# A change to a kernel

A Trainium2 kernel in Tile. Each change is traced through the code before it is run; then its result is given, and at the end why.

## The inputs

From the reference program:

~~~python
kernel_name = 'mk_perceiver_d1_seqx_r2_02f293'
~~~

The reference program's inputs, by name, type and shape:

~~~text
x: float32 [16, 64, 512]
ctx_768: float32 [16, 512, 384]
L0_xattn_Wq: float32 [512, 512]
L0_xattn_Wk: float32 [384, 512]
L0_xattn_Wv: float32 [384, 512]
L0_xattn_Wo: float32 [512, 512]
L0_xattn_bo: float32 [512]
L0_attn_Wq: float32 [512, 512]
L0_attn_Wk: float32 [512, 512]
L0_attn_Wv: float32 [512, 512]
L0_attn_Wf: float32 [16, 512]
L0_attn_Wg1: float32 [32, 512]
L0_attn_Wg2: float32 [512, 32]
L0_attn_ln_w: float32 [512]
L0_attn_Wo: float32 [512, 512]
L0_ffn_gate_w: float32 [512, 8]
L0_ffn_w1: float32 [8, 512, 2048]
L0_ffn_b1: float32 [8, 2048]
L0_ffn_w2: float32 [8, 2048, 512]
L0_ffn_b2: float32 [8, 512]
~~~

## The kernel

This version passes the check below. Parts that the changes do not touch are left out, as marked.

~~~python
import math
from contextlib import ExitStack
import concourse.bass as bass
import concourse.tile as tile
from concourse import mybir
from concourse.masks import make_identity, make_upper_triangular
from concourse._compat import with_exitstack
F32 = mybir.dt.float32
F32R = mybir.dt.float32r
I32 = mybir.dt.int32
U32 = mybir.dt.uint32
BF16 = mybir.dt.bfloat16
AF = mybir.ActivationFunctionType
ALU = mybir.AluOpType
AX = mybir.AxisListType
PSUM = bass.MemoryType.PSUM
DRAM = bass.MemoryType.DRAM
P = 128
NB, NQ, D = 16, 64, 512
NL, DC = 512, 384
NH, HD = 8, 64
T = NB * NQ
NT = T // P
KD = D // P
KC = DC // P
KL = NL // P
EPS = 1e-5
NE, NF = 8, 2048
CAPS = [336, 304, 288, 272, 264, 256, 256, 256]
NOVER = -(-(T - min(CAPS)) // P)
SE = T + P
RING = 17
RAW = 6
S4 = 23
S2 = 11
NPAD = 2
LEAD = 1
FAR = float(1 << 20)
def f32(ap):
    return ap.bitcast(F32)
@with_exitstack
def block(
    ctx: ExitStack,
    tc: tile.TileContext,
    x, ctxT, ctxN, wq, wk, wv, wo, bo,
    gq, gk, gv, wgf, wg2, lnw, go,
    gate, w1, w2, b12,
    out,
):
    nc = tc.nc
    const = ctx.enter_context(tc.tile_pool(name="const", bufs=1))
    dram = ctx.enter_context(tc.tile_pool(name="dram", bufs=1, space=DRAM))
    small = ctx.enter_context(tc.tile_pool(name="small", bufs=3))
    ident = const.tile([P, P], F32, tag="ident", name="ident")
    make_identity(nc, ident)
    mhalf = const.tile([P, 1], F32, tag="mhalf", name="mhalf")
    nc.gpsimd.memset(mhalf, -0.5)
    def lo_of(lo, src, hi, eng=None):
        (eng or nc.vector).tensor_tensor(lo, src, f32(hi), ALU.subtract)
    def mm3(ps, sh, sl, mh, ml, first, last):
        nc.tensor.matmul(ps, sh, mh, start=first, stop=False)
        nc.tensor.matmul(ps, sh, ml, start=False, stop=False)
        nc.tensor.matmul(ps, sl, mh, start=False, stop=last)
    def layernorm(dst, src, eps, key):
        st = small.tile([P, 6], F32, tag="ln_st", name=f"ln_st_{key}")
        nc.vector.bn_stats(st, src)
        mv = small.tile([P, 2], F32, tag="ln_mv", name=f"ln_mv_{key}")
        nc.vector.bn_aggr(mv, st)
        rs = small.tile([P, 1], F32, tag="ln_rs", name=f"ln_rs_{key}")
        nc.gpsimd.tensor_scalar(rs, mv[:, 1:2], eps, None, ALU.add)
        nc.gpsimd.tensor_tensor(rs, rs, mhalf, ALU.pow)
        nc.vector.tensor_scalar(dst, src, mv[:, 0:1], rs, ALU.subtract, ALU.mult)
    iotap = const.tile([P, 2], F32, tag="iotap", name="iotap")
    nc.gpsimd.iota(iotap, pattern=[[0, 2]], base=0, channel_multiplier=1, allow_small_or_imprecise_dtypes=True)
    iota8 = const.tile([P, NE], F32, tag="iota8", name="iota8")
    nc.gpsimd.iota(iota8, pattern=[[1, NE]], base=0, channel_multiplier=0, allow_small_or_imprecise_dtypes=True)
    estart = const.tile([P, NE], F32, tag="estart", name="estart")
    nc.gpsimd.tensor_scalar(estart, iota8, float(SE), None, ALU.mult)
    tri = const.tile([P, P], BF16, tag="tri", name="tri")
    make_upper_triangular(nc, tri, val=1.0, diag=False)
    ones = const.tile([P, P], BF16, tag="ones", name="ones")
    nc.gpsimd.memset(ones, 1.0)
    run = const.tile([P, NE], BF16, tag="run", name="run")
    nc.gpsimd.memset(run, 0.0)
    euler = const.tile([P, 1], F32, tag="euler", name="euler")
    nc.gpsimd.memset(euler, math.e)
    cap = const.tile([P, 64], F32, tag="cap", name="cap")
# ... lines 88 to 92 left out
    reset = const.tile([16, 2, 64], F32, tag="reset", name="reset")
    nc.gpsimd.memset(reset, 1.0)
    nc.gpsimd.memset(reset[:, :, 0:1], 0.0)
    lw = const.tile([P, KD], F32, tag="lw", name="lw")
    nc.sync.dma_start(lw, lnw)
    a_d = [dram.tile([4, P, KC, 512], F32, tag=f"a_d{g}", name=f"a_d{g}") for g in range(4)]
    xs_d = [dram.tile([P, 2, D], F32, tag=f"xs_d{t}", name=f"xs_d{t}") for t in range(NT)]
    x1_d = [dram.tile([P, D], F32, tag=f"x1_d{t}", name=f"x1_d{t}") for t in range(NT)]
    dc_d = [dram.tile([P, 16, 64], F32, tag=f"dc_d{t}", name=f"dc_d{t}") for t in range(NT)]
    g_d = [dram.tile([96, P], F32, tag=f"g_d{t}", name=f"g_d{t}") for t in range(NT)]
    f_d = [dram.tile([2, 16, 64], F32, tag=f"f_d{t}", name=f"f_d{t}") for t in range(NT)]
    xn_d = dram.tile([T, D], F32, tag="xn_d", name="xn_d")
    tab_d = dram.tile([NE * SE, 4], F32, tag="tab_d", name="tab_d")
    main = ctx.enter_context(ExitStack())
    ring = main.enter_context(tc.tile_pool(name="ring", bufs=RING))
    rawp = main.enter_context(tc.tile_pool(name="rawp", bufs=RAW))
    pool4 = main.enter_context(tc.tile_pool(name="pool4", bufs=S4))
    pool2 = main.enter_context(tc.tile_pool(name="pool2", bufs=S2))
    psum = main.enter_context(tc.tile_pool(name="psum", bufs=2, space=PSUM))
    def s4(shape, dt, name):
        return pool4.tile(shape, dt, tag="s4", name=name)
    def s2(shape, dt, name):
        return pool2.tile(shape, dt, tag="s2", name=name)
    def pst(shape, name):
        return psum.tile(shape, F32, tag="t", name=name, bufs=2)
    def psu(shape, name):
        return psum.tile(shape, F32, tag="u", name=name, bufs=2)
    def psw(shape, name):
        return psum.tile(shape, F32, tag="w", name=name, bufs=4)
    turn = [0]
    def split(hi, lo, raw, pool_share=0):
        nc.scalar.copy(hi, raw)
        turn[0] += 1
        on_pool = pool_share and turn[0] % pool_share == 0
        lo_of(lo, raw, hi, nc.gpsimd if on_pool else nc.vector)
    def stream(src, key, n=512, pool_share=0, scale=None):
        c = ring.tile([P, 2, 512], F32R, tag="ring", name=f"c_{key}")
        r = rawp.tile([P, 512], F32, tag="raw", name=f"r_{key}")
        nc.sync.dma_start(r[:, 0:n], src)
        if scale is not None:
            nc.vector.tensor_scalar(r[:, 0:n], r[:, 0:n], scale, None, ALU.mult)
        split(c[:, 0, 0:n], c[:, 1, 0:n], r[:, 0:n], pool_share)
        return c
    gw = const.tile([P, KD, NE], F32, tag="gw", name="gw")
    GT = 256
    NG = T // GT
    def normed(g):
        xs = [s4([P, KD, GT], F32R, f"pxs_{g}_{i}") for i in range(2)]
        for u in range(GT // P):
            t = g * (GT // P) + u
            xt = s2([P, D], F32, f"pxt_{t}")
            nc.sync.dma_start(xt, x[t * P:(t + 1) * P, :])
            layernorm(xt, xt, EPS, f"a{t}")
            pt = pst([P, KD, P], f"ppt_{t}")
            for k in range(KD):
                nc.tensor.transpose(pt[:, k, :], xt[:, k * P:(k + 1) * P], ident)
            cs = slice(u * P, (u + 1) * P)
            nc.scalar.copy(xs[0][:, :, cs], pt)
            lo_of(xs[1][:, :, cs], pt, xs[0][:, :, cs])
        return xs
    def queries(g, xs):
        qd = [s4([P, 4, GT], F32R, f"qd_{g}_{i}") for i in range(2)]
        ql = [s4([64, 4, GT], F32R, f"ql_{g}_{i}") for i in range(2)]
        for j in range(4):
            pq = psu([P, GT], f"pq_{g}_{j}")
            js = slice(j * P, (j + 1) * P)
            for k in range(KD):
                mm3(pq, wqc[k][:, 0, js], wqc[k][:, 1, js], xs[0][:, k, :], xs[1][:, k, :], k == 0, k == KD - 1)
            for u in range(2):
                i, h = j // 2, 2 * (j % 2) + u
                src = pq[64 * u:64 * u + 64, :]
                nc.scalar.mul(qd[i][0:64, h, :], src, 0.125)
                nc.scalar.mul(qd[i][64:128, h, :], src, 0.125)
                nc.vector.scalar_tensor_tensor(
                    ql[i][:, h, :], src, 0.125, f32(qd[i][0:64, h, :]), ALU.mult, ALU.subtract)
        return qd, ql
    def fold(g, qd, ql, chunks=range(KC)):
        nb = GT // NQ
        for c in chunks:
            st = [s4([P, 2, NH, NQ], F32, f"ast_{g}_{c}_{i}") for i in range(2)]
            cs = slice(c * P, (c + 1) * P)
            for h in range(0, NH, 2):
                pa = psw([P, 2, nb, NQ], f"pa_{g}_{c}_{h}")
                for u in range(2):
                    pf = pa[:, u].rearrange("p b q -> p (b q)")
                    i, hh = (h + u) // 4, (h + u) % 4
                    nc.tensor.matmul(pf, stk[h + u][:, cs], qd[i][:, hh, :], start=True, stop=False)
                    nc.tensor.matmul(pf, stk[h + u][0:64, cs], ql[i][:, hh, :], start=False, stop=True)
                for i in range(2):
                    dst = st[i][:, :, h:h + 2, :].rearrange("p b h q -> p h b q")
                    src = pa[:, :, 2 * i:2 * i + 2, :]
                    if i or h == 0:
                        nc.vector.tensor_copy(dst, src)
                    else:
                        nc.scalar.copy(dst, src)
            for i in range(2):
                nc.sync.dma_start(
                    a_d[g][2 * i:2 * i + 2, :, c, :].rearrange("b p f -> p b f"),
                    st[i].rearrange("p b h q -> p b (h q)"))
    xs = [normed(0)]
    wqc = [stream(wq[:, k, :], f"wq{k}") for k in range(KD)]
    stk = []
    for h in range(NH):
        r = rawp.tile([P, 512], F32, tag="raw", name=f"rawk_{h}")
        nc.sync.dma_start(r[:, 0:DC], wk[:, h, :])
        if h % 2 == 0:
            pair = s4([P, 2, DC], F32R, f"stk_{h}")
        w = pair[:, h % 2, :]
        nc.scalar.copy(w, r[:, 0:DC])
        lo_of(w[64:128, :], r[64:128, 0:DC], w[64:128, :])
        stk.append(w)
    qq = []
    for g in range(NG):
        if g + 1 < NG:
            xs.append(normed(g + 1))
        qq.append(queries(g, xs[g]))
        if g > 0:
            fold(g - 1, *qq[g - 1])
    def load(b):
        aa, tt = [], []
        for c in range(KC):
            aa.append(stream(a_d[b // 4][b % 4, :, c, :], f"a{b}_{c}"))
            tt.append(stream(ctxT[b, :, c, :], f"t{b}_{c}"))
        nn = [stream(ctxN[b, :, l, :], f"n{b}_{l}", DC, 1) for l in range(KL)]
        return aa, tt, nn
    def resident(src, n, tag):
        ws = []
        for i in range(n):
            w = s4([P, 2, 512], F32R, f"{tag}_{i}")
            r = rawp.tile([P, 512], F32, tag="raw", name=f"raw_{tag}_{i}")
            nc.sync.dma_start(r, src[:, i, :])
            split(w[:, 0, :], w[:, 1, :], r)
            ws.append(w)
        return ws
    def scores(b, hp, aa, tt):
        pss = psu([P, NL], f"s_{b}_{hp}")
        hs = slice(hp * P, (hp + 1) * P)
        for c in range(KC):
            mm3(pss, aa[c][:, 0, hs], aa[c][:, 1, hs], tt[c][:, 0, :], tt[c][:, 1, :], c == 0, c == KC - 1)
        nm = small.tile([P, 1], F32, tag="nm", name=f"nm_{b}_{hp}")
        nc.vector.tensor_reduce(nm, pss, AX.X, ALU.max, negate=True)
        p = s2([P, NL], F32, f"p_{b}_{hp}")
        sm = small.tile([P, 1], F32, tag="sm", name=f"sm_{b}_{hp}")
        nc.scalar.activation(p, pss, AF.Exp, bias=nm, accum_out=sm)
        ri = small.tile([P, 1], F32, tag="ri", name=f"ri_{b}_{hp}")
        nc.vector.reciprocal(ri, sm)
        nc.vector.tensor_scalar(p, p, ri, None, ALU.mult)
        return p
    def transp(b, hp, p, pt):
        pp = pst([P, KL, P], f"t_{b}_{hp}")
        for l in range(KL):
            nc.tensor.transpose(pp[:, l, :], p[:, l * P:(l + 1) * P], ident)
        hs = slice(hp * P, (hp + 1) * P)
        for i in range(2):
            ls = slice(2 * i, 2 * i + 2)
            nc.scalar.copy(pt[i][0][:, :, hs], pp[:, ls, :])
            lo_of(pt[i][1][:, :, hs], pp[:, ls, :], pt[i][0][:, :, hs])
    def ctx_av(b, c, nn, pt, o):
        po = psw([P, NH, NQ], f"o_{b}_{c}")
        pf = po.rearrange("p h q -> p (h q)")
        cs = slice(c * P, (c + 1) * P)
        for l in range(KL):
            mm3(pf, nn[l][:, 0, cs], nn[l][:, 1, cs], pt[l // 2][0][:, l % 2, :], pt[l // 2][1][:, l % 2, :], l == 0, l == KL - 1)
        nc.scalar.copy(o[0][:, :, b % 2, :], po)
        lo_of(o[1][:, :, b % 2, :], po, o[0][:, :, b % 2, :])
    def value_fold(t, oo):
        at = s4([P, 2, KD, P], F32R, f"at_{t}")
# ... lines 260 to 288 left out
    def spread(t, xn):
        pt = pst([P, KD, P], f"tx1_{t}")
        for k in range(KD):
            nc.tensor.transpose(pt[:, k, :], xn[:, k * P:(k + 1) * P], ident)
        xs = s4([P, 2, KD, P], F32R, f"xs_{t}")
        nc.scalar.copy(xs[:, 0], pt)
        lo_of(xs[:, 1], pt, xs[:, 0])
        nc.sync.dma_start(xs_d[t], f32(xs).rearrange("p i k q -> p i (k q)"))
        return xs
    def decays(t, xs):
# ... lines 299 to 301 left out
        g1 = small.tile([96, P], F32R, tag="g1", name=f"g1_{t}", bufs=2)
# ... lines 303 to 306 left out
        az = small.tile([16, P], F32, tag="az", name=f"az_{t}", bufs=2)
        nc.scalar.activation(az, pf[32:48, :], AF.Abs)
        nc.scalar.activation(az, az, AF.Exp, scale=-1.0)
        nc.scalar.activation(az, az, AF.Ln, bias=1.0)
        nc.vector.scalar_tensor_tensor(az, pf[32:48, :], 0.0, az, ALU.min, ALU.subtract)
        fc = small.tile([16, P], F32, tag="fc", name=f"fc_{t}", bufs=2)
# ... lines 313 to 319 left out
    def decay_matrix(t, fc, fb):
        pft = psw([P, 16], f"pft_{t}")
        nc.tensor.transpose(pft, fc, ident[0:16, 0:16])
        fs = small.tile([P, 16], F32, tag="fs", name=f"fs_{t}")
        nc.vector.tensor_copy(fs, pft)
        nc.vector.tensor_tensor(fb, fb, fs.unsqueeze(2).to_broadcast([P, 16, 64]), ALU.subtract)
        nc.gpsimd.tensor_tensor(fb, fb, cap.unsqueeze(1).to_broadcast([P, 16, 64]), ALU.add)
        nc.scalar.activation(fb, fb, AF.Exp)
        nc.sync.dma_start(dc_d[t], fb)
    nxt = load(0)
    wgs = const.tile([P, 2, KD, 48], F32R, tag="wgs", name="wgs")
    rg = rawp.tile([P, KD, 48], F32, tag="raw", name="raw_wg")
# ... lines 332 to 334 left out
    todo = []
    def later(when, fn):
        todo.append((when, fn))
    def due(when):
        for item in [i for i in todo if i[0] <= when]:
            todo.remove(item)
            item[1]()
    def finish(t, b, oo):
        box = {}
        def put(key, fn):
            def go():
                box[key] = fn()
            return go
        later((b, 1), put("at", lambda: value_fold(t, oo)))
        later((b, 2), put("xn", lambda: project(t, box["at"])))
        later((b, 3), put("xs", lambda: spread(t, box["xn"])))
        later((b + 1, 0), put("f", lambda: decays(t, box["xs"])))
        later((b + 1, 2), put("d", lambda: decay_matrix(t, *box["f"])))
    box = {}
    puts = []
    def sparse_tiles(i, *names):
        for nm in names:
            z = s4([P, 8, 2, 64], F32, f"{nm}{i}")
            nc.vector.memset(z, 0.0)
            pads[nm, i] = z
    def halves(t):
        return [(b, slice(64 * b, 64 * b + 64)) for b in range(2)]
    def front(t):
        def pad(n):
            return pads[n, t % NPAD]
        def fetch():
            xs = s4([P, 2, KD, P], F32R, f"gxs_{t}")
            nc.gpsimd.dma_start(xs.rearrange("p i k q -> p i (k q)"), xs_d[t])
            g1 = small.tile([96, P], F32R, tag="g1", name=f"gg1_{t}", bufs=2)
            nc.gpsimd.dma_start(g1, g_d[t])
            box["xs", t] = xs
            box["g1", t] = g1
        def dense(name):
            xs = box["xs", t]
            pm = psw([P, D], f"p{name}_{t}")
            for k in range(KD):
                w = glw[name][k]
                mm3(pm, xs[:, 0, k, :], xs[:, 1, k, :], w[:, 0, :], w[:, 1, :], k == 0, k == KD - 1)
            return pm
        def keys():
            pk = dense("gk")
            ks = s2([P, D], F32, f"ks_{t}")
            nc.scalar.activation(ks, pk, AF.Silu)
            k2 = s2([P, D], F32, f"k2_{t}")
            nc.vector.tensor_tensor(k2, ks, ks, ALU.mult)
            ss = small.tile([P, 16], F32, tag="ss", name=f"ss_{t}")
            nc.vector.tensor_reduce(ss, k2.rearrange("p (h e) -> p h e", h=16), AX.X, ALU.add)
            nc.vector.tensor_scalar(ss, ss, 1e-24, None, ALU.max)
            nc.gpsimd.tensor_tensor(ss, ss, mhalf.to_broadcast([P, 16]), ALU.pow)
            kp = pad("kp")
            kv = ks.rearrange("p (h e) -> p h e", h=16)
            for b, bs in halves(t):
                nc.vector.tensor_tensor(
                    kp[bs, :, b, :].rearrange("p j (h e) -> p j h e", h=2),
                    kv[bs].rearrange("p (j h) e -> p j h e", h=2),
                    ss[bs].rearrange("p (j h) -> p j h", h=2).unsqueeze(3).to_broadcast([64, 8, 2, 32]), ALU.mult)
        def silu_rows(name, n):
            dst = pad(n)
            pm = dense(name)
            for b, bs in halves(t):
                nc.scalar.activation(dst[bs, :, b, :], pm[bs].rearrange("p (j e) -> p j e", j=8), AF.Silu)
        def gates():
            pg = psw([P, D], f"pg_{t}")
            nc.tensor.matmul(pg, box["g1", t], box["w2s"], start=True, stop=True)
            th = s2([P, 8, 2, 32], F32, f"gth_{t}")
            nc.scalar.activation(th.rearrange("p j h e -> p (j h e)"), pg, AF.Tanh, scale=0.5)
            box["th", t] = th
        return [fetch, keys, lambda: silu_rows("gq", "qp"), lambda: silu_rows("gv", "vp"), gates]
    def middle(t):
        def pad(n):
            return pads[n, t % (2 if n == "qt" else NPAD)]
        def fetch():
            dc = s4([P, 16, 64], F32, f"dc_{t}")
            nc.sync.dma_start(dc, dc_d[t])
            box["dc", t] = dc
        def turn_q():
            qp, qt = pad("qp"), pad("qt")
            for s in range(2):
                pt = pst([P, 4, P], f"tq_{t}_{s}")
                for j in range(4):
                    nc.tensor.transpose(pt[:, j, :], qp[:, 4 * s + j].rearrange("p b e -> p (b e)"), ident)
                for b in range(2):
                    for h in range(2):
                        rs = slice(64 * b + 32 * h, 64 * b + 32 * h + 32)
                        dst = qt[rs, 4 * s:4 * s + 4, h, :]
                        src = pt[rs, :, 64 * b:64 * b + 64]
                        if h:
                            nc.scalar.copy(dst, src)
                        else:
                            nc.vector.tensor_copy(dst, src)
        def turn_k():
            kp = pad("kp")
            kt = s4([P, 8, P], F32, f"kt_{t}")
            for s in range(2):
                pt = pst([P, 4, P], f"tk_{t}_{s}")
                for j in range(4):
                    nc.tensor.transpose(pt[:, j, :], kp[:, 4 * s + j].rearrange("p b e -> p (b e)"), ident)
                if s:
                    nc.vector.tensor_copy(kt[:, 4 * s:4 * s + 4, :], pt)
                else:
                    nc.scalar.copy(kt[:, 4 * s:4 * s + 4, :], pt)
            box["kt", t] = kt
        def weigh(s):
            kt, dc, qt = box["kt", t], box["dc", t], pad("qt")
            pss = psu([P, 4, P], f"ps_{t}_{s}")
            for j in range(4):
                i = 4 * s + j
                nc.tensor.matmul(pss[:, j, :], kt[:, i, :], qt[:, i].rearrange("p h t -> p (h t)"), start=True, stop=True)
            pa = s2([P, 4, P], F32, f"pa_{t}_{s}")
            nc.vector.tensor_tensor(pa, pss, dc[:, 8 * s:8 * s + 8, :].rearrange("p (j h) t -> p j (h t)", h=2), ALU.mult)
            box["pa", t, s] = pa
        def values(s):
            th, pa, vp = box["th", t], box["pa", t, s], pad("vp")
            if s == 0:
                box["o2", t] = s2([P, 8, 2, 32], F32, f"o2_{t}")
            o2 = box["o2", t]
            po = psu([P, 4, 2, 64], f"po_{t}_{s}")
            for j in range(4):
                i = 4 * s + j
                nc.tensor.matmul(po[:, j].rearrange("p b e -> p (b e)"), pa[:, j, :],
                                 vp[:, i].rearrange("p b e -> p (b e)"), start=True, stop=True)
            for b, bs in halves(t):
                for h in range(2):
                    nc.vector.scalar_tensor_tensor(
                        o2[bs, 4 * s:4 * s + 4, h, :], th[bs, 4 * s:4 * s + 4, h, :], 1.0,
                        po[64 * h:64 * h + 64, :, b, 32 * h:32 * h + 32], ALU.add, ALU.mult)
            if s:
                o = o2.rearrange("p j h e -> p (j h e)")
                layernorm(o, o, 4 * EPS, f"c{t}")
        return [fetch, turn_q, turn_k, lambda: (weigh(0), weigh(1)), lambda: (values(0), values(1))]
    def back(t):
        def turn_o():
            o = box["o2", t].rearrange("p j h e -> p (j h e)")
            pt = pst([P, KD, P], f"to_{t}")
            for k in range(KD):
                nc.tensor.transpose(pt[:, k, :], o[:, k * P:(k + 1) * P], ident)
            ot = s4([P, 2, KD, P], F32R, f"ot_{t}")
            nc.scalar.copy(ot[:, 0], pt)
            lo_of(ot[:, 1], pt, ot[:, 0])
            box["ot", t] = ot
            x1 = s2([P, D], F32, f"x1_{t}")
            nc.sync.dma_start(x1, x1_d[t])
            box["x1", t] = x1
        def close():
            ot, x1 = box["ot", t], box["x1", t]
            pw = psw([P, D], f"pw2_{t}")
            for k in range(KD):
                w = glw["go"][k]
                mm3(pw, ot[:, 0, k, :], ot[:, 1, k, :], w[:, 0, :], w[:, 1, :], k == 0, k == KD - 1)
            nc.vector.tensor_tensor(x1, pw, x1, ALU.add)
            nc.sync.dma_start(out[t * P:(t + 1) * P, :], x1)
            xe = s2([P, D], F32, f"xe_{t}")
            layernorm(xe, x1, EPS, f"d{t}")
            nc.sync.dma_start(xn_d[t * P:(t + 1) * P, :], xe)
            box["xe", t] = xe
        return [turn_o, close]
    def route(t):
        def turn_x():
            xe = box["xe", t]
            pt = pst([P, KD, P], f"tx_{t}")
            for k in range(KD):
                nc.tensor.transpose(pt[:, k, :], xe[:, k * P:(k + 1) * P], ident)
            xt = s2([P, KD, P], F32, f"xt_{t}")
            nc.scalar.copy(xt, pt)
            box["xt", t] = xt
        def choose():
            xt = box["xt", t]
            pl = psw([P, NE], f"pl_{t}")
            for k in range(KD):
                nc.tensor.matmul(pl, xt[:, k, :], gw[:, k, :], start=k == 0, stop=k == KD - 1)
            lg = small.tile([P, NE], F32, tag="lg", name=f"lg_{t}")
            nc.vector.tensor_copy(lg, pl)
            v8 = small.tile([P, 8], F32, tag="v8", name=f"v8_{t}")
            nc.vector.max(v8, lg)
            i8 = small.tile([P, 8], U32, tag="i8", name=f"i8_{t}")
            nc.vector.max_index(i8, v8, lg)
            ix = small.tile([P, 2], F32, tag="ix", name=f"ix_{t}")
            nc.vector.tensor_copy(ix, i8[:, 0:2])
            mk = small.tile([P, 2, NE], F32, tag="mk", name=f"mk_{t}")
            for i in range(2):
                nc.vector.tensor_scalar(mk[:, i, :], iota8, ix[:, i:i + 1], None, ALU.is_equal)
            ms = small.tile([P, NE], BF16, tag="ms", name=f"ms_{t}")
            nc.vector.tensor_tensor(ms, mk[:, 0, :], mk[:, 1, :], ALU.add)
            box["mk", t] = v8, mk, ms
        def place():
            v8, mk, ms = box["mk", t]
            pp = psw([P, NE], f"pp_{t}")
            nc.tensor.matmul(pp, tri, ms, start=True, stop=False)
            nc.tensor.matmul(pp, ones, run, start=False, stop=True)
            pb = small.tile([P, NE], F32, tag="pb", name=f"pb_{t}")
            nc.vector.tensor_tensor(pb, pp, estart, ALU.add)
            sl = small.tile([P, 2, NE], F32, tag="sl", name=f"sl_{t}")
            nc.vector.tensor_tensor(sl, mk, pb.unsqueeze(1).to_broadcast([P, 2, NE]), ALU.mult)
            sf = small.tile([P, 2], F32, tag="sf", name=f"sf_{t}")
            nc.vector.tensor_reduce(sf, sl, AX.X, ALU.add)
            si = small.tile([P, 2], I32, tag="si", name=f"si_{t}")
            nc.vector.tensor_copy(si, sf)
            nc.vector.tensor_tensor(run, run, ms, ALU.add)
            dv = small.tile([P, 1], F32, tag="dv", name=f"dv_{t}")
            nc.vector.tensor_tensor(dv, v8[:, 1:2], v8[:, 0:1], ALU.subtract)
            nc.gpsimd.tensor_tensor(dv, euler, dv, ALU.pow)
            rw = small.tile([P, 2, 4], F32, tag="rw", name=f"rw_{t}")
            nc.vector.tensor_scalar(rw[:, :, 0:2], iotap.unsqueeze(2).to_broadcast([P, 2, 2]), float(t * P), None, ALU.add)
            nc.vector.memset(rw[:, :, 3:4], 0.0)
            dn = small.tile([P, 1], F32, tag="dn", name=f"dn_{t}")
            nc.vector.tensor_scalar(dn, dv, 1.0, None, ALU.add)
            nc.vector.reciprocal(rw[:, 0, 2:3], dn)
            nc.vector.tensor_tensor(rw[:, 1, 2:3], dv, rw[:, 0, 2:3], ALU.mult)
            for i in range(2):
                put = nc.gpsimd.indirect_dma_start(
                    tab_d, bass.IndirectOffsetOnAxis(si[:, i:i + 1], 0), rw[:, i, :], None,
                    bounds_check=NE * SE - 1, oob_is_err=False)
                for other in puts:
                    tc.declare_no_dep(put.ins, other.ins, reason="no two choices share a slot")
                puts.append(put)
        return [turn_x, choose, place]
    def load_gla(n, src, scaled=False):
        glw[n] = [stream(src[:, k, :], f"{n}{k}", scale=lw[:, k:k + 1] if scaled else None) for k in range(KD)]
    def load_small():
        nc.sync.dma_start(gw, gate)
        tz = s2([P, NE * SE // P, 4], F32, "tz")
        nc.gpsimd.memset(tz, 0.0)
        nc.gpsimd.memset(tz[:, :, 1:2], FAR)
        nc.sync.dma_start(tab_d.rearrange("(p r) c -> p r c", p=P), tz)
    def load_gate():
        w2r = s2([96, D], F32, "w2r")
        for i in range(3):
            nc.sync.dma_start(w2r[32 * i:32 * i + 32, :], wg2)
        w2s = s2([96, D], F32R, "w2s")
        nc.scalar.copy(w2s, w2r)
        lo_of(w2s[32:64, :], w2r[32:64, :], w2s[32:64, :])
        box["w2s"] = w2s
    glw = {}
    pads = {}
    F = {t: front(t) for t in range(NT)}
    M = {t: middle(t) for t in range(NT)}
    B = {t: back(t) for t in range(NT)}
    R = {t: route(t) for t in range(NT)}
    for c in range(KC):
        later((0, c + 1), lambda c=c: fold(NG - 1, *qq[NG - 1], chunks=[c]))
    later((16, 0), lambda: sparse_tiles(0, "kp", "qp", "vp"))
    later((16, 0), F[0][0])
    later((16, 1), lambda: load_gla("gq", gq))
    later((16, 2), F[0][1])
    later((16, 3), lambda: load_gla("gv", gv))
    later((16, 3), F[0][2])
    for b in range(NB + 1):
        cur = None
        if b < NB:
            aa, tt, nn = nxt
            if b + 1 < NB:
                nxt = load(b + 1)
            pt = [[s4([P, 2, 512], F32R, f"pt_{b}_{l}_{i}") for i in range(2)] for l in range(2)]
            p = [None] * 4
            cur = (b, nn, pt, p)
        if b == 2:
            wvs = resident(wv, KC, "wvs")
            wos = resident(wo, KD, "wos")
        for hp in range(4):
            if cur is not None:
                p[hp] = scores(b, hp, aa, tt)
            if hp == 0 and prev is not None:
                transp(prev[0], 3, prev[3][3], prev[2])
                if prev[0] % 2 == 0:
                    oo = [[s4([P, NH, 2, NQ], F32R, f"oo_{b}_{c}_{i}") for i in range(2)] for c in range(KC)]
            due((b, hp))
            if hp > 0 and prev is not None:
                ctx_av(prev[0], hp - 1, prev[1], prev[2], oo[hp - 1])
            if hp > 0 and cur is not None:
                transp(b, hp - 1, p[hp - 1], pt)
        if prev is not None and prev[0] % 2:
            finish(prev[0] // 2, b + 1, oo)
        if b == 3:
            load_small()
        if b == NB - 1:
            load_gla("gk", gk)
        prev = cur
    load_gate()
    load_gla("go", go, True)
    def do(stage, t, i):
        if 0 <= t < NT:
            stage[t][i]()
    def steps(*items):
        for item in items:
            if item is not None:
                stage, t, i = item
                if 0 <= t < NT:
                    stage[t][i]()
    last = NB + 1
    for s in range(NT):
        f, m, k, r = s, s - LEAD, s - LEAD - 1, s - LEAD - 2
        if s == 0:
            sparse_tiles(0, "qt")
        if s == 1:
            sparse_tiles(1, "qt")
        if 0 < s < NPAD:
            sparse_tiles(s, "kp", "qp", "vp")
        if s > 0:
            steps((F, f, 0), (M, m, 0), (M, m, 1), (F, f, 1))
        due((last + s, 1))
        steps((R, r, 0), (M, m, 2), (B, k, 0))
        if s > 0:
            steps((F, f, 2))
# ... lines 643 to 646 left out
    ms = list(range(NT - LEAD, NT))
    bs = list(range(NT - LEAD - 1, NT))
    rs = list(range(NT - LEAD - 2, NT))
    for i in range(5):
        for t in ms:
            steps((M, t, i))
            if i == 2 and bs[0] < NT - LEAD:
                steps((B, bs[0], 0))
            if i == 3 and bs[0] < NT - LEAD:
                steps((B, bs.pop(0), 1))
    for t in bs:
        steps((B, t, 0))
        steps((R, rs[0], 0), (R, rs[0], 1))
        steps((B, t, 1))
        steps((R, rs.pop(0), 2))
    for t in rs:
        steps((R, t, 0), (R, t, 1), (R, t, 2))
    pc = psu([P, NE], "pc")
    nc.tensor.matmul(pc, ones, run, start=True, stop=True)
    key = const.tile([P, NE], F32, tag="key", name="key")
    nc.vector.scalar_tensor_tensor(key, pc, 8.0, iota8, ALU.mult, ALU.subtract)
    order = const.tile([P, 8], F32, tag="order", name="order")
    nc.vector.max(order, key)
    perm = const.tile([P, 8], U32, tag="perm", name="perm")
    nc.vector.max_index(perm, order, key)
    def rows(r, i):
        return min(P, CAPS[r] - i * P)
    def expert(r):
        return nc.sync.value_load(perm[0:1, r:r + 1], min_val=0, max_val=NE - 1)
    def gather(r, e):
        cap_r, nblk = CAPS[r], -(-CAPS[r] // P)
        tb = small.tile([P, 3, 4], F32, tag="tb", name=f"tb_{r}", bufs=3)
        ti = small.tile([P, 3, 2], I32, tag="ti", name=f"ti_{r}", bufs=3)
        nc.sync.dma_start(tb[:, 0:nblk, :], tab_d[bass.ds(e * SE, nblk * P), :].rearrange("(i p) c -> p i c", p=P))
        nc.vector.tensor_copy(ti[:, 0:nblk, :], tb[:, 0:nblk, 0:2])
        bs = small.tile([P, 1, 20], F32, tag="bs", name=f"bs_{r}", bufs=3)
        nc.sync.dma_start(bs, b12[:, bass.ds(e, 1), :])
        xs = [s4([P, 2, cap_r], F32R, f"exs_{r}_{k}") for k in range(KD)]
        for i in range(nblk):
            n = rows(r, i)
            xg = s2([P, D], F32, f"xg_{r}_{i}")
            nc.gpsimd.indirect_dma_start(
                xg[0:n], None, xn_d, bass.IndirectOffsetOnAxis(ti[0:n, i, 0:1], 0),
                bounds_check=T - 1, oob_is_err=False)
            pt = pst([P, KD, P], f"et_{r}_{i}")
            for k in range(KD):
                nc.tensor.transpose(pt[:, k, 0:n], xg[0:n, k * P:(k + 1) * P], ident[0:n, 0:n])
            cs = slice(i * P, i * P + n)
            for k in range(KD):
                nc.scalar.copy(xs[k][:, 0, cs], pt[:, k, 0:n])
                lo_of(xs[k][:, 1, cs], pt[:, k, 0:n], xs[k][:, 0, cs])
        return tb, ti, bs, xs
    def expert_stream(w, e, fg, name):
        return [stream(w[bass.ds(e, 1), fg, :, 512 * i:512 * i + 512].rearrange("e p f -> p (e f)"), f"{name}_{i}")
                for i in range(4)]
    def up(r, fg, w, bs, xs):
        gs = [s4([P, 2, CAPS[r]], F32R, f"gs_{r}_{fg}_{f}") for f in range(4)]
        for f in range(4):
            pu = psu([P, CAPS[r]], f"pu_{r}_{fg}_{f}")
            fs = slice(f * P, (f + 1) * P)
            for k in range(KD):
                mm3(pu, w[k][:, 0, fs], w[k][:, 1, fs], xs[k][:, 0, :], xs[k][:, 1, :], k == 0, k == KD - 1)
            g = s2([P, CAPS[r]], F32, f"g_{r}_{fg}_{f}")
            nc.scalar.activation(g, pu, AF.Gelu, bias=bs[:, 0, 4 * fg + f:4 * fg + f + 1])
            nc.scalar.copy(gs[f][:, 0, :], g)
            lo_of(gs[f][:, 1, :], g, gs[f][:, 0, :])
        return gs
    def down(r, fg, w, gs, py):
        for k in range(KD):
            for f in range(4):
                mm3(py[k], w[f][:, 0, k * P:(k + 1) * P], w[f][:, 1, k * P:(k + 1) * P], gs[f][:, 0, :], gs[f][:, 1, :],
                    fg == 0 and f == 0, fg == 3 and f == 3)
    def combine(r, tb, ti, bs, py):
        yt = [s4([P, 2, CAPS[r]], F32, f"yt_{r}_{k}") for k in range(2)]
        for k in range(KD):
            nc.vector.tensor_scalar(yt[k // 2][:, k % 2], py[k], bs[:, 0, 16 + k:17 + k], None, ALU.add)
        for i in range(-(-CAPS[r] // P)):
            n = rows(r, i)
            pt = pst([P, KD, P], f"ey_{r}_{i}")
            for k in range(KD):
                nc.tensor.transpose(pt[0:n, k, :], yt[k // 2][:, k % 2, i * P:i * P + n], ident)
            y = s2([P, D], F32, f"y_{r}_{i}")
            nc.vector.tensor_scalar(y[0:n], pt[0:n].rearrange("p k q -> p (k q)"), tb[0:n, i, 2:3], None, ALU.mult)
            nc.gpsimd.indirect_dma_start(
                out, bass.IndirectOffsetOnAxis(ti[0:n, i, 1:2], 0), y[0:n], None,
                bounds_check=T - 1, oob_is_err=False, compute_op=ALU.add)
    pend = None
    e = expert(0)
    wu = expert_stream(w1, e, 0, "w1_0_0")
    nxt = e, gather(0, e)
    for r in range(NE):
        e, (tb, ti, bs, xs) = nxt
        py = [psw([P, CAPS[r]], f"py_{r}_{k}") for k in range(KD)]
        for fg in range(4):
            if r + fg > 0:
                wu = expert_stream(w1, e, fg, f"w1_{r}_{fg}")
            gs = up(r, fg, wu, bs, xs)
            if pend is not None:
                down(*pend[0])
                if pend[1] is not None:
                    combine(*pend[1])
            wd = expert_stream(w2, e, fg, f"w2_{r}_{fg}")
            pend = ((r, fg, wd, gs, py), (r, tb, ti, bs, py) if fg == 3 else None)
            if fg == 0 and r + 1 < NE:
                f = expert(r + 1)
                nxt = f, gather(r + 1, f)
    down(*pend[0])
    combine(*pend[1])
    main.close()
    with ExitStack() as ph:
        sb = ph.enter_context(tc.tile_pool(name="pe_sb", bufs=1))
        ps = ph.enter_context(tc.tile_pool(name="pe_ps", bufs=1, space=PSUM))
        caps = sb.tile([P, NE], F32, tag="caps", name="caps")
        for r in range(NE):
            nc.gpsimd.memset(caps[:, r:r + 1], float(8 * CAPS[r]))
        ov = sb.tile([P, NE], F32, tag="ov", name="ov")
        nc.vector.tensor_tensor(ov, order, caps, ALU.subtract)
        need = sb.tile([P, 3, NE], F32, tag="need", name="need")
        nc.vector.tensor_scalar(need[:, 0, :], ov, 0.0, None, ALU.is_gt)
        some = sb.tile([P, 1], F32, tag="some", name="some")
        nc.vector.tensor_reduce(some, need[:, 0, :], AX.X, ALU.add)
        somei = sb.tile([P, 1], I32, tag="somei", name="somei")
        nc.vector.tensor_copy(somei, some)
        over = nc.values_load(somei[0:1, 0:1], min_val=0, max_val=NE)
        with tc.If(over > 0):
            for j in range(1, NOVER):
                nc.vector.scalar_tensor_tensor(need[:, 0, :], ov, float(8 * P * j), need[:, 0, :], ALU.is_gt, ALU.add)
            nc.vector.tensor_copy(need[:, 1, :], perm)
            nc.vector.tensor_scalar(caps, caps, 0.125, None, ALU.mult)
            nc.vector.scalar_tensor_tensor(need[:, 2, :], need[:, 1, :], float(SE), caps, ALU.mult, ALU.add)
            plan = sb.tile([P, 3, NE], I32, tag="plan", name="plan")
            nc.vector.tensor_copy(plan, need)
            with tc.For_i(0, NE, 1) as r:
# ... lines 780 to 782 left out
                with tc.For_i(0, blocks, 1) as j:
                    tb = sb.tile([P, 4], F32, tag="tb", name="otb")
                    ti = sb.tile([P, 2], I32, tag="ti", name="oti")
                    nc.sync.dma_start(tb, tab_d[bass.ds(row + j * P, P), :])
                    nc.vector.tensor_copy(ti, tb[:, 0:2])
                    xg = sb.tile([P, D], F32, tag="xg", name="oxg")
                    nc.gpsimd.indirect_dma_start(
                        xg, None, xn_d, bass.IndirectOffsetOnAxis(ti[:, 0:1], 0), bounds_check=T - 1, oob_is_err=False)
                    pt = ps.tile([P, KD, P], F32, tag="t", name="oet")
                    for k in range(KD):
                        nc.tensor.transpose(pt[:, k, :], xg[:, k * P:(k + 1) * P], ident)
                    xt = sb.tile([P, KD, P], F32, tag="oxt", name="oxt")
                    nc.vector.tensor_copy(xt, pt)
                    bs = sb.tile([P, 1, 20], F32, tag="bs", name="obs")
                    nc.sync.dma_start(bs, b12[:, bass.ds(e, 1), :])
                    py = [ps.tile([P, P], F32, tag=f"y{k}", name=f"opy_{k}") for k in range(KD)]
                    for fg in range(4):
                        r1 = sb.tile([P, 1, 2048], F32, tag="r1", name=f"or1_{fg}")
                        nc.sync.dma_start(r1, w1[bass.ds(e, 1), fg].rearrange("e p f -> p e f"))
                        r2 = sb.tile([P, 1, 2048], F32, tag="r2", name=f"or2_{fg}")
                        nc.sync.dma_start(r2, w2[bass.ds(e, 1), fg].rearrange("e p f -> p e f"))
                        g = sb.tile([P, 4, P], F32, tag="g", name=f"og_{fg}")
                        for f in range(4):
                            pu = ps.tile([P, P], F32, tag="u", name=f"opu_{fg}_{f}")
# ... lines 807 to 814 left out
                    yt = sb.tile([P, KD, P], F32, tag="yt", name="oyt")
                    for k in range(KD):
                        nc.vector.tensor_scalar(yt[:, k, :], py[k], bs[:, 0, 16 + k:17 + k], None, ALU.add)
                    pt2 = ps.tile([P, KD, P], F32, tag="t", name="oey")
                    for k in range(KD):
                        nc.tensor.transpose(pt2[:, k, :], yt[:, k, :], ident)
                    y = sb.tile([P, D], F32, tag="y", name="oy")
# ... lines 822 to 825 left out
def layout(inputs):
    import numpy as np
    def pm(w):
        w = np.asarray(w)
        k = w.shape[0] // P
        return w.reshape(k, P, -1).transpose(1, 0, 2)
# ... lines 832 to 856 left out
def kernel(**inputs):
# ... lines 858 to 862 left out
    for name, a in layout(inputs).items():
        a = _np.ascontiguousarray(a)
        arrays[f"in_{name}"] = a
        args.append(nc.dram_tensor(f"in_{name}", a.shape, mybir.dt.from_np(a.dtype), kind="ExternalInput").ap())
    out = nc.dram_tensor("out_0", (T, D), F32, kind="ExternalOutput").ap()
# ... lines 868 to 872 left out
~~~

## The check

Each version is built for the chip and then run in the instruction-level simulator with its race detector on. The run must end, and the outputs must be finite and agree with the reference within bounds. A version can fail by a data race, a semaphore race, a deadlock, NaN or inf, wrong values, a read of memory that it has not written, or a refusal by the build. The simulator fills memory that was never written with NaN and refuses most reads of bytes that still belong to an earlier tile. Tile gives a tile its slot at its first write; tiles of one tag take their slots in the order in which the code first writes them, while other ready work may be reordered; a deadlock over slots is found when the kernel is built. The race detector takes semaphore waits and drains, with what follows from them, as order. Queue order serves between TensorE's matmuls and transposes, except in the row-tile case below; on another engine it does not order a compute instruction's write after an earlier compute instruction's read, whatever the distance. It also counts as data races, when nothing orders them, two engines on one PSUM bank and 32-partition quadrant, reads included; two matmuls from different row tiles of one tiling mode into one bank and quadrant; and two Pool instructions in which different Q7 cores both read or both write the same 16 partitions, the cores being counted from each operand's start partition. A wait on an engine's compute instruction covers its earlier compute instructions. Most reads of SBUF or PSUM bytes last written under another tensor's name are refused, padding included.

## Change 1, to the kernel above

~~~diff
--- before.py
+++ after.py
@@ -29,9 +29,10 @@
 CAPS = [336, 304, 288, 272, 264, 256, 256, 256]
 NOVER = -(-(T - min(CAPS)) // P)
 SE = T + P
-RING = 17
+RING = 12
 RAW = 6
-S4 = 23
+S4 = 22
+S3 = 9
 S2 = 11
 NPAD = 2
 LEAD = 1
@@ -106,11 +107,14 @@
     main = ctx.enter_context(ExitStack())
     ring = main.enter_context(tc.tile_pool(name="ring", bufs=RING))
     rawp = main.enter_context(tc.tile_pool(name="rawp", bufs=RAW))
+    pool3 = main.enter_context(tc.tile_pool(name="pool3", bufs=S3))
     pool4 = main.enter_context(tc.tile_pool(name="pool4", bufs=S4))
     pool2 = main.enter_context(tc.tile_pool(name="pool2", bufs=S2))
     psum = main.enter_context(tc.tile_pool(name="psum", bufs=2, space=PSUM))
     def s4(shape, dt, name):
         return pool4.tile(shape, dt, tag="s4", name=name)
+    def s3(shape, dt, name):
+        return pool3.tile(shape, dt, tag="s3", name=name)
     def s2(shape, dt, name):
         return pool2.tile(shape, dt, tag="s2", name=name)
     def pst(shape, name):
@@ -125,8 +129,11 @@
         turn[0] += 1
         on_pool = pool_share and turn[0] % pool_share == 0
         lo_of(lo, raw, hi, nc.gpsimd if on_pool else nc.vector)
-    def stream(src, key, n=512, pool_share=0, scale=None):
-        c = ring.tile([P, 2, 512], F32R, tag="ring", name=f"c_{key}")
+    def stream(src, key, n=512, pool_share=0, scale=None, room=None):
+        if room is None:
+            c = ring.tile([P, 2, n], F32R, tag="ring", name=f"c_{key}")
+        else:
+            c = room([P, 2, n], F32R, f"c_{key}")
         r = rawp.tile([P, 512], F32, tag="raw", name=f"r_{key}")
         nc.sync.dma_start(r[:, 0:n], src)
         if scale is not None:
@@ -213,7 +220,7 @@
         for c in range(KC):
             aa.append(stream(a_d[b // 4][b % 4, :, c, :], f"a{b}_{c}"))
             tt.append(stream(ctxT[b, :, c, :], f"t{b}_{c}"))
-        nn = [stream(ctxN[b, :, l, :], f"n{b}_{l}", DC, 1) for l in range(KL)]
+        nn = [stream(ctxN[b, :, l, :], f"n{b}_{l}", DC, 1, room=s3) for l in range(KL)]
         return aa, tt, nn
     def resident(src, n, tag):
         ws = []
@@ -696,11 +703,11 @@
                 nc.scalar.copy(xs[k][:, 0, cs], pt[:, k, 0:n])
                 lo_of(xs[k][:, 1, cs], pt[:, k, 0:n], xs[k][:, 0, cs])
         return tb, ti, bs, xs
-    def expert_stream(w, e, fg, name):
-        return [stream(w[bass.ds(e, 1), fg, :, 512 * i:512 * i + 512].rearrange("e p f -> p (e f)"), f"{name}_{i}")
+    def expert_stream(w, e, fg, name, room=None):
+        return [stream(w[bass.ds(e, 1), fg, :, 512 * i:512 * i + 512].rearrange("e p f -> p (e f)"), f"{name}_{i}", room=room)
                 for i in range(4)]
     def up(r, fg, w, bs, xs):
-        gs = [s4([P, 2, CAPS[r]], F32R, f"gs_{r}_{fg}_{f}") for f in range(4)]
+        gs = [s3([P, 2, CAPS[r]], F32R, f"gs_{r}_{fg}_{f}") for f in range(4)]
         for f in range(4):
             pu = psu([P, CAPS[r]], f"pu_{r}_{fg}_{f}")
             fs = slice(f * P, (f + 1) * P)
@@ -745,7 +752,7 @@
                 down(*pend[0])
                 if pend[1] is not None:
                     combine(*pend[1])
-            wd = expert_stream(w2, e, fg, f"w2_{r}_{fg}")
+            wd = expert_stream(w2, e, fg, f"w2_{r}_{fg}", s4)
             pend = ((r, fg, wd, gs, py), (r, tb, ti, bs, py) if fg == 3 else None)
             if fg == 0 and r + 1 < NE:
                 f = expert(r + 1)
~~~

### Trace

1. Hunks in order.
 - Constants: `RING` 17 to 12, `S4` 23 to 22, new `S3 = 9`.
 - A new SBUF pool `pool3`, tag `s3`, and helper `s3(...)`.
 - `stream` gains `room`. With no room it takes `ring.tile([P, 2, n])`, otherwise `room([P, 2, n], ...)`.
 - `load`: the four `nn` tiles go to `s3`, shape [128, 2, 384].
 - `expert_stream` passes `room` on, and `gs` in `up` moves from `s4` to `s3`.
 - `wd` goes to `s4` instead of the ring.

2. Shapes and names. The ring tile is still [P,2,512] for every remaining caller, since all of them use n=512. An `nn` tile is now [P,2,384], and `ctx_av` reads `nn[l][:, 0, cs]` with cs up to 384, so it stays inside. `split` writes `c[:, 0, 0:n]` and `c[:, 1, 0:n]`, the whole tile, before any read. `gs` keeps its shape and its writers. `wd` in `s4` is 4096 bytes, the size of that tag. Engines and operands are unchanged, so no legality question is left here.

3. Space in bytes per partition.
 - Main pools before: 17·4096 + 6·2048 + 23·4096 + 11·2048 = 198656.
 - After: 12·4096 = 49152, raw 12288, s3 9·3072 = 27648, s4 22·4096 = 90112, s2 22528. The sum is 201728, which is 3072 more.
 - Printed `const` tiles: ident 512, tri 256, ones 256, cap 256, reset 512, gw 128, wgs 1536, and ten small ones at 32 each (mhalf, iotap, iota8, estart, run, euler, lw, key, order, perm) = 320. The sum is 3776.
 - Printed `small` tags: six at 32·3 = 576; g1, az, fc at 1024 each = 3072; fs and ss 384; lg, v8, i8, ix 384; mk and sl 384; ms, pb, sf, si, dv, rw, dn 672; tb 192, ti 96, bs 288. The sum is 6048.
 - Total 211552, against about 208 KiB = 212992, which the Trainium skill's SBUF page gives as usable. About 1,200 bytes remain, and hidden lines of `decays` or `project` could add tags. The printed tiles fit.

4. Attention, ring. Each `load` takes 3 `aa` and 3 `tt`. At trip b=0, `load(1)` brings the live count to 6+6 = 12. At b=7, `load(8)` needs the slots of batch 6, whose last reader is `scores(6, 3)`, earlier in the code. At b=15 there is no load, and `load_gla("gk", gk)` takes 4 beside 6. Twelve is exactly enough. In the first phase `wqc` holds 4 and `load(0)` adds 6, giving 10.

5. Attention, s3. During trip b the `nn` of b-1 are still read by `ctx_av(prev[0], hp - 1, ...)`, those of b are live, and `load(b + 1)` wants four more: 12 against 9. Does this close a circle? One tile of b+1 gets the ninth slot and three wait with their raw tiles, which leaves three of six raw slots. `ctx_av` of b-1 needs `pt`, a `w` PSUM tile and `oo`, none of which depends on the waiting `nn`. After hp=3 the four old slots come back. At b=2 `resident` can rotate through the three free raw slots. No circle forms.

6. s4 at 22 in attention. wvs+wos hold 7, `pt` of two batches 8, `oo` 6. A new `oo[c]` is first written in `ctx_av` at hp=c+1, after `value_fold` at (b,1) has read the old ones. With 7 resident, 6 old `oo`, 4 old `pt` and `at`, the count there is 18; after that 8 `pt`, 7, and `oo` with one transient come to about 22 or less. `value_fold` and `project` are partly unseen. Nothing printed exceeds 22.

7. Expert phase. s3: `up` allocates 4 `gs` while the previous 4 wait for `down`, so 8 of 9. s4: `xs` 4 + next `xs` 4 + the previous `wd` 4, then the new `wd` 4 after `down`, with `yt` 2, at most 18 of 22. Ring: `wu` only, 4 plus the next 4 = 8. These fit.

8. GLA phase, ring. The callers without `room` are `load_gla("gk")` at b=15, `gq` at (16,1), `gv` at (16,3) and `go` after the batch loop. Each runs `stream(src[:, k, :], ...)` for four k into `glw[n]`. The order of first writes is gk 4, gq 4, gv 4, go 4. After the attention tiles drain, gk, gq and gv fill 4+4+4 = 12 slots. `go` asks for slots 13 to 16. Before the change 17 slots held all 16.

9. Can any of the first twelve be released before `go` is needed? `keys()` reads `glw["gk"]` through `dense("gk")`, and `steps((F, f, 0), ..., (F, f, 1))` runs it for f=1..7. `(F, f, 2)` reads `gq` for the same t. `gv` is read in item 3 of `front`, whose later calls are in lines left out (643 to 646), but each tile's `vp` needs it. So the slots return only after t=7, at s=7.

10. When is `go` needed? `close()` of tile k=s-2 reads `glw["go"][k]` in `mm3(pw, ...)`. `(B, k, 1)` is not visible in the loop's printed part, but the tail calls item 1 only for t from NT-2=6 on, so closes 0 to 5 must lie in the omitted lines of s=2..7.

11. Might the scheduler run all fronts first and so free the ring? `pw2_0` carries tag `w`, and its first write waits for `go`. Tiles of one tag are first written in code order, so the `pgk_t` of later fronts, same tag `w`, stand behind `pw2_0`. `ks_t` and `k2_t` share the `s2` tag with `x1_0` and `xe_0` as well, and `xe_0` depends on `close`. The cycle is: `go` waits for gk's slots, gk's release waits for front 7, front 7's `w` tile waits for `pw2_0`, and `pw2_0` waits for `go`. It holds even if closes 0 to 5 were placed a step later.

12. Weighing. The space margin is thin, about 1,200 bytes, with some unseen tiles, so a refusal for space is the second candidate. The moved tiles bring no new race, since every slot reuse is ordered by Tile. The ring demand of 16 long-lived weight tiles against 12 slots is certain on every schedule. The forecast is that the build finds a deadlock over slots at the `go` weights.

Verdict before the run: it deadlocks (chance of passing: 4 in 100).

### Result

The version deadlocked.

~~~text
DeadlockException: Deadlock detected!
Tile rw_3_6779 (needed by I-6780, InstTensorScalarPtr from kernel.py::549) is waiting for a slot of tag 'rw' of pool 'small' (bufs=3); all of that tag's slots are held by rw_0_6110, rw_1_6333, rw_2_6556.
Tile c_go0_5450 (needed by I-5454, InstTensorCopy from kernel.py::128) is waiting for a slot of tag 'ring' of pool 'ring' (bufs=12); all of that tag's slots are held by c_gk0_5243, c_gk1_5248, c_gk2_5253, c_gk3_5258, c_gq0_5312, c_gq1_5317, c_gq2_5322, c_gq3_5327, c_gv0_5393, c_gv1_5398, c_gv2_5403, c_gv3_5408.
Tile gg1_4_6156 (needed by I-6157, InstDMACopy from kernel.py::376) is waiting for a slot of tag 'g1' of pool 'small' (bufs=2); all of that tag's slots are held by gg1_2_5763, gg1_3_5933.
If the tiles on a line above must be live at the same time, raise bufs= for their tag or give some of them another tag.
  line 875, in kernel: with tile.TileContext(nc) as tc:
~~~

## Trying a fix

Steps 8 to 11 found it: `c_go0_5450` waits on `ring`, whose 12 slots hold `gk`, `gq` and `gv`. `rw_3_6779` and `gg1_4_6156` look like followers. `go` needs four slots elsewhere; `s4` has them once `value_fold` and `project` of tile 7 have released `oo`, `wvs` and `wos`.

~~~diff
--- before.py
+++ after.py
@@ -561,6 +561,6 @@
                 puts.append(put)
         return [turn_x, choose, place]
-    def load_gla(n, src, scaled=False):
-        glw[n] = [stream(src[:, k, :], f"{n}{k}", scale=lw[:, k:k + 1] if scaled else None) for k in range(KD)]
+    def load_gla(n, src, scaled=False, room=None):
+        glw[n] = [stream(src[:, k, :], f"{n}{k}", scale=lw[:, k:k + 1] if scaled else None, room=room) for k in range(KD)]
     def load_small():
         nc.sync.dma_start(gw, gate)
@@ -623,5 +623,4 @@
         prev = cur
     load_gate()
-    load_gla("go", go, True)
     def do(stage, t, i):
         if 0 <= t < NT:
@@ -640,4 +639,6 @@
         if s == 1:
             sparse_tiles(1, "qt")
+        if s == 2:
+            load_gla("go", go, True, s4)
         if 0 < s < NPAD:
             sparse_tiles(s, "kp", "qp", "vp")
~~~

The ring then carries 12 long-lived GLA weights, and `go` is written at s=2, before the first `close`. From there `s4` holds 8 pads, 4 `go` and about five of `gxs`, `dc`, `kt`, `ot` and a transient, some 17 of 22. At the old place, 7 residents and 6 `oo` would have pushed it past 22. Space is unchanged. The risks are left-out `s4` users and a later deadlock that this one hid. Chance of passing: 84 in 100.

The patched version passed the check.

The pass confirms that twelve ring slots suffice once `go` draws on `s4`; the patched version was not run on a chip. The patch cures the fault and gives up only the earlier load of `go`. "would have pushed it past 22" holds in code order, 23 with `at_7`, but proves no deadlock: `oo` and `wvs` may return first. That place stays untested. Where `close` and the `gv` projection stand was guessed from left-out lines.

## Why change 1 failed

A tag must have a slot for every tile that stays live until a reader which itself waits for a further tile of that tag, and a slot for that further tile as well. The rule follows from the stated check: slots are given at first write, in code order per tag. Before the change `RING = 17` left one slot beyond all four projections' weights, so `go` never waited for an earlier one to be released.

On a chip. The build stops while the instructions are being ordered, so no program exists and nothing reaches a chip.

The trace in hindsight. The forecast was right. Step 8 decided it, and steps 9 to 11 closed the cycle. Step 10 inferred the `close` calls from left-out lines, and step 6 rested partly on the left-out `value_fold` and `project`. The patched version passed with `S3 = 9`, `S4 = 22` and the changed pools, which bears out that space and the slots of attention and of the expert phase suffice, steps 3 and 5 to 7; the refusal for space weighed in step 12 did not come. The trace did not count `s4` in the gated phase, where the repair puts `go`, nor foresee the `rw` and `g1` lines.

To carry over. When a change shrinks a shared tag's `bufs` or moves more tiles into the tag, count in every phase the tiles that stay live together, weights kept for a whole loop above all, and check whether their last readers stand behind the tile that still needs a slot.
